# A change to a kernel

A Trainium2 kernel in raw Bass. Each change is traced through the code before it is run; then its result is given, and at the end why.

## The inputs

From the reference program:

~~~python
kernel_name = 'mk_adj_preln_d2_adj_512_3db684'
~~~

The reference program's inputs, by name, type and shape:

~~~text
x: float32 [4096, 512]
adj: float32 [4096, 4096]
L0_gnn_W: float32 [8, 512, 64]
L0_gnn_a_origin: float32 [8, 64]
L0_gnn_a_dst: float32 [8, 64]
L1_gnn_Wks: float32 [8, 512, 64]
L1_gnn_Wqs: float32 [8, 512, 64]
L1_gnn_Wvs: float32 [8, 512, 64]
L1_gnn_Wo: float32 [8, 64, 512]
~~~

## The kernel

This version passes the check below. Parts that the changes do not touch are left out, as marked.

~~~python
import concourse.bass as bass
from concourse import mybir
from contextlib import ExitStack
F32 = mybir.dt.float32
BF16 = mybir.dt.bfloat16
FP16 = mybir.dt.float16
FP8 = mybir.dt.float8e4
U8 = mybir.dt.uint8
U16 = mybir.dt.uint16
ALU = mybir.AluOpType
ACT = mybir.ActivationFunctionType
AX = mybir.AxisListType
RMAX = bass.bass_isa.ReduceOp.max
P = 128
N = 4096
D = 512
H = 8
HD = D // H
NT = N // P
FC = D // P
PAIRS = H // 2
BLK = 512
NB = N // BLK
TB = BLK // P
CH = 4
KC = NT // CH
CW = N // CH
# ... lines 28 to 44 left out
KB = 1024
def graph_layers(nc, x, adj, w0, a_dst, wk, wq, wv, wo, out):
    ctx = ExitStack()
    with ctx:
        def sb(name, shape, dt):
            return ctx.enter_context(nc.sbuf_tensor(name, shape, dt))
        def sem(name):
            return ctx.enter_context(nc.semaphore(name))
        adjt_dram = nc.dram_tensor("adjt_dram", [NT, P, N], U8, kind="Internal").ap()
        x1_dram = nc.dram_tensor("x1_dram", [N, D], F32, kind="Internal").ap()
        w_dram = nc.dram_tensor("w_dram", [4, P, 2 * FC * D], FP16, kind="Internal").ap()
        q_dram = nc.dram_tensor("q_dram", [NB, PAIRS, P, 2 * BLK], FP16, kind="Internal").ap()
        nodes = sb("nodes", [P, NT, D], F32)
        wide = sb("wide", [P, 96 * KB // 4], F32)
        work = sb("work", [P, 45568 // 4], F32)
        def part(region, at, nbytes, dt):
            return region[:, at // 4:(at + nbytes) // 4].bitcast(dt)
        hta = part(wide, 0, 4 * KB, F32).rearrange("p (b c n) -> p b c n", b=2, c=FC)
        ha = part(wide, 4 * KB, 8 * KB, F32).rearrange("p (b n) -> p b n", b=TB)
        w0_sb = part(wide, 12 * KB, 8 * KB, F32).rearrange("p (c n) -> p c n", c=FC)
        adst = part(wide, 20 * KB, 2 * KB, F32)
        prod = part(wide, 22 * KB, 4 * KB, F32).rearrange("p (b n) -> p b n", b=2)
        wf = part(wide, 28 * KB, 32 * KB, F32).rearrange("p (m n) -> p m n", m=4)
        wsplit = part(wide, 60 * KB, 32 * KB, FP16).rearrange("p (m s n) -> p m s n", m=4, s=2)
        emx = part(wide, 0, 96 * KB, BF16).rearrange("p (t s n) -> p t s n", t=NT, s=3)
        emx_pair = part(wide, 0, 96 * KB, FP16).rearrange("p (t s n) -> p t s n", t=NT, s=3)
        tall = part(work, 38 * KB, KB, F32).rearrange("p (t h) -> p t h", t=NT)
        expt = part(work, 39 * KB, KB, F32).rearrange("p (t h) -> p t h", t=NT)
        esplit = part(work, 40 * KB, 3 * KB // 2, BF16).rearrange("p (t s h) -> p t s h", t=NT, s=3)
        esplit_pair = part(work, 40 * KB, 3 * KB // 2, FP16).rearrange("p (t s h) -> p t s h", t=NT, s=3)
        erest = part(work, 42 * KB, KB, F32).rearrange("p (t h) -> p t h", t=NT)
        adjf = part(work, 0, 16 * KB, F32).rearrange("p (c n) -> p c n", c=CH)
        edges = part(work, 16 * KB, 4 * KB, BF16).rearrange("p (b n) -> p b n", b=2)
        packed = part(work, 20 * KB, 4 * KB, U16).rearrange("p (s n) -> p s n", s=HALVES)
        turned = part(work, 24 * KB, 12 * KB, U16).rearrange("p (b g n) -> p b g n", b=AB, g=NT // 2)
        turned_bytes = part(work, 24 * KB, 12 * KB, U8).rearrange("p (b n) -> p b n", b=AB)
        adjt_bytes = part(work, 24 * KB, 12 * KB, U8).rearrange("p (b g n w) -> p b g n w", b=AB, g=NT // 2, w=2)
        adjt = part(work, 24 * KB, 12 * KB, FP8).rearrange("p (b g n w) -> p b g n w", b=AB, g=NT // 2, w=2)
        xt = part(work, 36 * KB, 4 * KB, F32).rearrange("p (b n) -> p b n", b=2)
        att0 = part(work, 42 * KB, 2 * KB, F32)
        halves = part(work, 0, 8 * KB, FP16).rearrange("p (j s n) -> p j s n", j=TB, s=2)
        wq_sb = part(work, 24 * KB, 8 * KB, FP16).rearrange("p (s c n) -> p s c n", s=2, c=FC)
        wk_sb = part(work, 8 * KB, 8 * KB, FP16).rearrange("p (s c n) -> p s c n", s=2, c=FC)
        wv_sb = part(work, 16 * KB, 8 * KB, FP16).rearrange("p (s c n) -> p s c n", s=2, c=FC)
        wo_sb = part(work, 24 * KB, 8 * KB, FP16).rearrange("p (s c n) -> p s c n", s=2, c=FC)
# ... lines 90 to 95 stand in the diff
        mask_all = part(wide, 64 * KB, 16 * KB, U8).rearrange("p (t k n) -> p t k n", t=TB, k=NT)
        mask = part(wide, 64 * KB, 16 * KB, U8).rearrange("p (t g n w) -> p t g n w", t=TB, g=NT // 2, w=2)
        qs = [part(wide, at * KB, 2 * KB, FP16).rearrange("p (s n) -> p s n", s=2) for at in (92, 94, 80, 82)]
        own_prob = [part(wide, at * KB, 4 * KB, F32).rearrange("p (h n) -> p h n", h=2) for at in (84, 88)]
        last_values = part(wide, 84 * KB, 2 * KB, F32)
        xo_last = part(wide, 88 * KB, 4 * KB, F32).rearrange("p (b n) -> p b n", b=2)
        prob = part(work, 0, PB * 4 * KB, F32).rearrange("p (b h n) -> p b h n", b=PB, h=2)
        mask_float = part(wide, 64 * KB, 16 * KB, FP8).rearrange("p (t g n w) -> p t g n w", t=TB, g=NT // 2, w=2)
        pool_sum = part(work, 16 * KB, 4 * KB, F32).rearrange("p (h n) -> p h n", h=2)
        own_sum = part(work, 20 * KB, 4 * KB, F32).rearrange("p (h n) -> p h n", h=2)
        xo = part(work, 40 * KB, 4 * KB, F32).rearrange("p (b n) -> p b n", b=2)
        ot = part(work, 32 * KB, 8 * KB, F32).rearrange("p (r n) -> p r n", r=PAIRS)
        ot_pair = part(work, 32 * KB, 8 * KB, FP16).rearrange("p (r s n) -> p r s n", r=PAIRS, s=2)
        identf = sb("identf", [P, P], F32)
        identb = sb("identb", [P, P], BF16)
        headones = sb("headones", [P, P], BF16)
        onesf = sb("onesf", [P, P], F32)
        loops = sb("loops", [P, P], U8)
        blocker = part(work, 44 * KB, 256, BF16)
        vscale = part(work, 44 * KB + 256, 128, F32)
        stats = sb("stats", [P, TB, 6], F32)
        mv = sb("mv", [P, NT, 2], F32)
        mv1 = sb("mv1", [P, 2, 2], F32)
        mva = sb("mva", [P, TB, 2], F32)
        std = sb("std", [P, NT], F32)
        rstd = sb("rstd", [P, NT], F32)
# ... lines 122 to 132 left out
        nm2_two, nm2_max = ext[0:2, 0:2], ext[0:2, 2:3]
        nm2, nm2_all = small[:, 40:42], small[:, 42:44]
        s_prod, s_root, alpha, neg_shift = (small[:, k:k + 1] for k in (44, 45, 46, 47))
        bank = [ctx.enter_context(nc.psum_tensor(f"bank{i}", [P, BLK], F32)) for i in range(6, 8)]
        score = [ctx.enter_context(nc.psum_tensor(f"score{i}", [P, 2, BLK], F32)) for i in range(SB)]
        bank = [sc[:, e, :] for sc in score for e in range(2)] + [b[:, :] for b in bank]
# ... lines 139 to 155 left out
        adj_in = [sem(f"adj_in{c}") for c in range(CH)]
        c_cast, c_pack, c_first, c_mm, c_acc = (sem(n) for n in ("c_cast", "c_pack", "c_first", "c_mm", "c_acc"))
        turned_in = [[sem(f"turned_in{b}_{s}") for s in range(HALVES)] for b in range(AB)]
        blocker_ready, flipped, own_exp = sem("blocker_ready"), sem("flipped"), sem("own_exp")
# ... lines 160 to 164 left out
        wq_in, wk_in, wv_in, wo_in = (sem(n) for n in ("wq_in", "wk_in", "wv_in", "wo_in"))
# ... lines 166 to 168 left out
        d_h, d_h_hi, d_h_lo, d_v, d_vout = (sem(n) for n in ("d_h", "d_h_hi", "d_h_lo", "d_v", "d_vout"))
        ht_in = [sem(f"ht_in{u}") for u in range(2)]
        d_qk, d_hi, d_lo, d_sq, d_nrm, d_nmax = (sem(n) for n in ("d_qk", "d_hi", "d_lo", "d_sq", "d_nrm", "d_nmax"))
        q_out = [sem(f"q_out{r}") for r in range(PAIRS)]
        d_nm2_turned, d_nm2_max, d_nm2_sent = (sem(n) for n in ("d_nm2_turned", "d_nm2_max", "d_nm2_sent"))
        pool_back = sem("pool_back")
        exp_there = sem("exp_there")
        d_nm2, d_nm2_all, d_sprod, d_root, d_shift = (sem(n) for n in ("d_nm2", "d_nm2_all", "d_sprod", "d_root", "d_shift"))
        q_in = [sem(f"q_in{r}") for r in range(PAIRS)]
        mask_in = [sem(f"mask_in{c}") for c in range(CH)]
        s_ready, s_exp, p_masked, pv_done, den_done = (sem(n) for n in ("s_ready", "s_exp", "p_masked", "pv_done", "den_done"))
# ... lines 180 to 187 left out
        PRODUCTS = [(a, b, c) for c in range(FC) for a, b in ((0, 0), (0, 1), (1, 0))]
# ... lines 189 to 201 left out
        after = {20: 0, 22: 1, 26: 2, 28: 3}
# ... lines 203 to 209 left out
        assert all(at % TOGETHER == 1 for at, (kind, k) in enumerate(ring) if kind == "scores" and k % NT in OWN)
        def projected(g, idx, s):
            if idx < PAIRS:
                return keys[:, s, idx, bass.ds(g * BLK, BLK)]
            return qst[:, idx - PAIRS, s, :]
# ... lines 215 to 218 left out
        PACK_AT = {(NB - 4 + i // 3, 1 + i % 3): i for i in range(3 * CH - 1)}
        TURN_AT = {(NB - 3, 0): (0, 0), (NB - 3, 3): (0, 1), (NB - 2, 2): (1, 0), (NB - 1, 0): (1, 1), (NB - 1, 3): (2, 0)}
        def settled(engine):
            engine.sem_inc(waits_passed, 1)
        block = ctx.enter_context(nc.Block())
        @block.sync
        def _(sp):
            for r in range(PAIRS):
                sp.sem_inc(q_out[r], 16)
            for g in range(NB):
                sp.dma_start(nodes[:, g * TB:(g + 1) * TB, :].rearrange("p (a b) d -> p a b d", b=2),
                             x[g * BLK:(g + 1) * BLK, :].rearrange("(a p b) d -> p a b d", p=P, b=2)).then_inc(x_in[min(g, 2 * AHEAD)], 16)
                if g == 0:
                    for c in range(FC):
# ... lines 233 to 235 left out
            for m, w in enumerate((wq, wk, wv, wo)):
                for c in range(FC):
# ... lines 238 to 242 left out
            def load_adj(n, c):
                sp.wait_ge(c_cast, CH * n + c + 1)
# ... lines 245 to 255 left out
            def store_x1(t):
                sp.wait_ge(c_x1, 2 + t + 1)
                sp.dma_start(x1_dram[t * P:(t + 1) * P, :], nodes[:, t, :]).then_inc(x1_out if t < EARLY else x1_last_out, 16)
            for c in range(CH):
                load_adj(0, c)
            def store_split(m):
                sp.wait_ge(w_lo, m + 1)
                sp.dma_start(w_dram[m, :, :], wsplit[:, m, :, :].rearrange("p s n -> p (s n)")).then_inc(w_out, 16)
            store_split(0)
            store_split(1)
            for c in range(CH):
                load_adj(1, c)
            store_split(2)
            store_split(3)
            for n in range(2, AB + 1):
                for c in range(CH):
                    load_adj(n, c)
            load_x(0)
            load_x(1)
            def load_split(dst, m, s):
                sp.dma_start(dst.rearrange("p s c n -> p (s c n)"), w_dram[m, :, :]).then_inc(s, 16)
            def load_projections():
                sp.wait_ge(w_out, 16 * 4)
                sp.wait_ge(c_cast, CH + CH * NT)
                load_split(wk_sb, 1, wk_in)
                for b in range(AB):
                    for h in range(HALVES):
                        sp.wait_ge(turned_in[b][h], 16 * ((NT - 1 - b) // AB + 1))
                load_split(wv_sb, 2, wv_in)
# ... lines 285 to 291 stand in the diff
                    load_projections()
                store_adjt(t)
                if t + AB + 1 < NT:
                    for c in range(CH):
                        load_adj(t + AB + 1, c)
                if t == NT - 1:
                    sp.wait_ge(c_early, 1)
                    turn_rows(0)
                store_x1(t)
                if t + 2 < NT:
                    load_x(t + 2)
            sp.wait_ge(c_mm, 2 + NT)
            for b in range(AB):
                sp.wait_ge(adjt_out[b], 16 * ((NT - 1 - b) // AB + 1))
            load_split(wq_sb, 0, wq_in)
            def store_q(g, r):
                sp.wait_ge(d_lo, 2 + g * 8 + PAIRS + r + 1)
                settled(sp)
                sp.dma_start(q_dram[bass.ds(g, 1), r, :, :].rearrange("o p n -> (o p) n"),
                             qst[:, r, :, :].rearrange("p s n -> p (s n)")).then_inc(q_out[r], 16)
            def load_q(qb, r):
                sp.wait_ge(s_ready, STEPS * qb + NT * (r + 1))
                settled(sp)
                sp.dma_start(qs[r].rearrange("p s n -> p (s n)"),
                             q_dram[bass.ds(qb, 1), r, :, :].rearrange("o p n -> (o p) n")).then_inc(q_in[r], 16)
            def load_mask(qb, c):
                sp.wait_ge(p_masked, STEPS * qb + STEPS - NT + KC * (c + 1))
                settled(sp)
                sp.dma_start(mask_all[:, :, c * KC:(c + 1) * KC, :].rearrange("p t k n -> p t (k n)"),
                             adjt_dram[bass.ds(qb * TB, TB), :, c * CW:(c + 1) * CW].rearrange("t p n -> p t n")
                             ).then_inc(mask_in[c], 16)
            for g in range(NB - 1):
                if g:
                    sp.wait_ge(d_qk, 2 + 8 * g)
                turn_rows(g + 1)
                for r in range(PAIRS):
                    store_q(g, r)
# ... lines 329 to 338 stand in the diff
            load_q(0, 2)
            load_q(0, 3)
            sp.wait_ge(d_qk, 2 + 8 * NB)
            load_split(wo_sb, 3, wo_in)
            def load_block(qb):
                load_q(qb, 0)
                load_q(qb, 1)
                load_q(qb, 2)
                for c in range(CH - 1):
                    load_mask(qb, c)
                load_q(qb, 3)
                load_mask(qb, CH - 1)
            def load_x1(qb, r):
                sp.wait_ge(out_stored[r % 2], 16 * (2 * qb + r // 2 + 1))
                settled(sp)
                sp.dma_start(xo[:, r % 2, :], x1_dram[bass.ds(qb * BLK + r * P, P), :]).then_inc(xo_in[r % 2], 16)
            def store_out(qb, r):
                sp.wait_ge(out_ready, TB * qb + r + 1)
                settled(sp)
                sp.dma_start(out_rows[bass.ds(qb * (TB // 2) + r // 2, 1), r % 2, :, :].rearrange("o p d -> (o p) d"), xo[:, r % 2, :]).then_inc(out_stored[r % 2], 16)
            def finish_block(qb):
                load_x1(qb, 0)
                load_x1(qb, 1)
                store_out(qb, 0)
                load_x1(qb, 2)
# ... lines 364 to 386 left out
        def _(pool):
            nc.gpsimd.memset(identf[:, :], 0.0).then_inc(zeroed, 1)
            nc.gpsimd.memset(identb[:, :], 0.0).then_inc(zeroed, 1)
            nc.gpsimd.memset(onesf[:, :], 1.0).then_inc(consts_ready, 1)
            nc.gpsimd.memset(eps_c, EPS).then_inc(consts_ready, 1)
            nc.gpsimd.memset(esplit[:, :, 2, :], 0.0).then_inc(e_zero, 1)
            nc.gpsimd.memset(vscale[:, :], 1.0).then_inc(zeroed, 1)
            pool.wait_ge(zeroed, 3)
            for kt in OWN:
                nc.gpsimd.memset(vscale[:, kt:kt + 1], float(EDGE_BYTE)).then_inc(consts_ready, 1)
            for m in (identf, identb):
# ... lines 398 to 407 left out
            def low_rows(g):
                for j in range(TB):
# ... lines 410 to 412 left out
                    settled(pool)
                    nc.gpsimd.tensor_tensor(halves[:, j, 1, :], hd[:, j % 2, :], halves[:, j, 0, :], ALU.subtract).then_inc(d_h_lo, 1)
            def squares(g):
                for idx in range(8):
                    pool.wait_ge(d_hi, g * 8 + idx + 1)
                    pool.wait_ge(d_nrm, g * 8 + idx + 1)
                    high = projected(g, idx, 0)
                    nc.gpsimd.tensor_tensor(sq[:, idx % 2, :], high, high, ALU.mult).then_inc(d_sq, 1)
# ... lines 421 to 428 left out
            for qb in range(NB):
                for r in range(PAIRS):
                    pair = PAIRS * qb + r
                    for n in range(1, len(SHARED)):
                        k = r * NT + SHARED[n]
                        pool.wait_ge(p_masked, STEPS * (qb + 1) + k + 1)
                        if n == 1:
                            pool.wait_ge(sums_joined, pair + 1)
                            nc.gpsimd.tensor_tensor(pool_sum, prob[:, (shared_place(k) - 1) % PB, :, :],
                                                    prob[:, shared_place(k) % PB, :, :], ALU.add).then_inc(pool_added, 1)
                        else:
                            pool.wait_ge(pool_added, POOL_ADDS * (pair + 1) + n - 1)
                            nc.gpsimd.tensor_tensor(pool_sum, pool_sum, prob[:, shared_place(k) % PB, :, :], ALU.add).then_inc(pool_added, 1)
        @block.scalar
        def _(act):
            act.wait_ge(consts_ready, CONSTS)
            act.sem_inc(a_mx, 2)
            def std_a(g):
                act.wait_ge(aggr_done, TB * (g + 1))
                settled(act)
                nc.scalar.activation(std[:, bass.ds(g * TB, TB)], mv[:, bass.ds(g * TB, TB), 1], ACT.Sqrt, bias=eps_c).then_inc(std_done, 1)
            def norm_a(g, j):
# ... lines 451 to 454 left out
                nc.scalar.activation(ha[:, j, :], nodes[:, bass.ds(t, 1), :].rearrange("p o d -> p (o d)"), ACT.Relu,
                                     bias=nmr[:, bass.ds(t, 1)], scale=rstd[:, bass.ds(t, 1)]).then_inc(a_h, 1)
            def block_a(g, more_stats, more, weights=(), at=None):
                if more_stats:
                    std_a(g + AHEAD)
                for j in range(TB):
# ... lines 461 to 463 left out
                    if weights:
                        m = weights[j // 2]
                        if j % 2 == 0:
                            act.wait_ge(w_scale, 1)
                            nc.scalar.activation(wf[:, m, :], wf[:, m, :], ACT.Copy, scale=wscale[:, m:m + 1]).then_inc(w_scaled, 1)
# ... lines 469 to 472 left out
                    settled(act)
                    nc.scalar.copy(nodes[:, bass.ds(t, 1), :].rearrange("p o d -> p (o d)"), bank[2 + j % 2]).then_inc(a_mx, 1)
                    if (at, j) in TURN_AT:
                        turn(*TURN_AT[at, j])
            def turn(n, h):
                b = n % AB
                act.wait_ge(c_pack, CH * n + CH // HALVES * (h + 1))
# ... lines 480 to 501 left out
            with act.If(is_wide > 0):
                nc.scalar.activation(esplit[:, :, 0, :], expt, ACT.Copy, scale=E_TOP).then_inc(e_hi, 1)
                act.wait_ge(e_rest, 1)
                nc.scalar.copy(esplit[:, :, 1, :], erest).then_inc(e_mid, 1)
                for g in range(len(GROUPS) + 1):
                    if g < len(GROUPS):
                        a, b = GROUPS[g]
                        act.wait_ge(b_val, g + 1)
                        nc.scalar.copy(emx[:, a:b, 0, :], nodes[:, a:b, :]).then_inc(b_hi, 1)
                    if g == 1:
                        turn(2, 1)
                    if g >= 1:
                        a, b = GROUPS[g - 1]
                        act.wait_ge(b_rest, g)
                        nc.scalar.copy(emx[:, a:b, 1, :], nodes[:, a:b, :]).then_inc(b_mid, 1)
            with act.Else():
                nc.scalar.activation(esplit_pair[:, :, 0, :], expt, ACT.Copy, scale=E_TOP).then_inc(e_hi, 1)
                for g, (a, b) in enumerate(GROUPS):
                    act.wait_ge(b_val, g + 1)
                    nc.scalar.copy(emx_pair[:, a:b, 0, :], nodes[:, a:b, :]).then_inc(b_hi, 1)
                    if g == 1:
                        turn(2, 1)
            for n in range(AB, NT):
                for h in range(HALVES):
                    turn(n, h)
            act.wait_ge(c_mv, EARLY)
            nc.scalar.activation(std[:, 0:EARLY], mv[:, 0:EARLY, 1], ACT.Sqrt, bias=eps_c).then_inc(std_done, 1)
            act.sem_inc(d_vout, 2)
            def norm_tile(t, j):
                row = nodes[:, bass.ds(t, 1), :].rearrange("p o d -> p (o d)")
                nc.scalar.activation(halves[:, j, 0, :], row, ACT.Relu, bias=nmr[:, bass.ds(t, 1)], scale=rstd[:, bass.ds(t, 1)]).then_inc(d_h_hi, 1)
                act.wait_ge(d_h_lo, t + 1)
                settled(act)
                nc.scalar.activation(hd[:, j % 2, :], row, ACT.Relu, bias=nmr[:, bass.ds(t, 1)], scale=rstd[:, bass.ds(t, 1)]).then_inc(d_h, 1)
            act.wait_ge(nmr_done, NB + 1)
            act.wait_ge(c_cast, CH + CH * NT)
            act.wait_ge(c_mm, 2 + NT - 2)
            act.wait_ge(adjt_out[AB - 1], 16 * (NT // AB))
            for j in range(TB):
                norm_tile(j, j)
            act.wait_ge(c_mv, NT)
# ... lines 543 to 557 stand in the diff
                        act.wait_ge(q_out[idx - PAIRS], 16 * (g + 1))
                        act.wait_ge(d_sq, g * 8 + idx - 3)
# ... lines 560 to 571 stand in the diff
                if r == 0 and not first:
                    act.wait_ge(wo_done, TB * qb)
                act.wait_ge(pv_done, PB + STEPS * qb + (r + 1) * NT)
                nc.scalar.copy(ot[:, r, :], bank[6]).then_inc(o_copied, 1)
            def attention_high(qb, r):
                act.wait_ge(divided, PAIRS * qb + r + 1)
                nc.scalar.copy(ot_pair[:, r, 0, :], bank[7]).then_inc(ot_high, 1)
            def flip(qb, kt):
                act.wait_ge(mask_in[kt // KC], 16 * (qb + 1))
                nc.scalar.activation(mask[:, :, kt // 2, :, kt % 2], mask[:, :, kt // 2, :, kt % 2], ACT.Copy, bias=float(EDGE_BYTE), scale=-1.0).then_inc(flipped, 1)
            def exps(qb, first):
                for at, (kind, k) in enumerate(ring):
                    if kind == "output":
                        continue
                    if k + LEAD in OWN:
                        flip(qb, k + LEAD)
                    act.wait_ge(s_ready, STEPS * (qb + 1) + k + 1)
                    sc = score[at % SB][:, :, :]
                    if k % NT in OWN:
                        place = own_place(k)
                        used = own_tile(place - OB)
                        if place >= OB or not first:
                            act.wait_ge(pv_done, PB + STEPS * qb + used + 1)
                        nc.scalar.activation(own_prob[place % OB], sc, ACT.Exp, bias=neg_shift, scale=alpha).then_inc(own_exp, 1)
                    nc.scalar.activation(sc, sc, ACT.Exp, bias=neg_shift, scale=alpha).then_inc(s_exp, 1)
                    if k % NT == 1 and k > NT:
# ... lines 598 to 608 left out
            nc.scalar.copy(last_values, bank[6]).then_inc(o_copied, 1)
# ... lines 610 to 614 left out
        def _(dve):
# ... lines 616 to 619 left out
            dve.sem_inc(c_cast, CH)
            dve.sem_inc(c_acc, 2)
            dve.sem_inc(c_x1, 2)
            def stats_a(g):
                for j in range(TB):
                    t = g * TB + j
                    nc.vector.bn_stats(stats[:, j, :], nodes[:, bass.ds(t, 1), :].rearrange("p o d -> p (o d)")).then_inc(stats_done, 1)
                for j in range(TB):
                    t = g * TB + j
                    dve.wait_ge(stats_done, t + 1)
                    settled(dve)
                    nc.vector.bn_aggr(mva[:, j, :], stats[:, j, :]).then_inc(mva_done, 1)
                dve.wait_ge(mva_done, TB * (g + 1))
                nc.vector.tensor_copy(mv[:, bass.ds(g * TB, TB), :], mva[:, :, :]).then_inc(aggr_done, TB)
            def factors_a(g):
                cols = bass.ds(g * TB, TB)
                dve.wait_ge(std_done, g + 1)
                settled(dve)
                nc.vector.reciprocal(rstd[:, cols], std[:, cols]).then_inc(rstd_done, 1)
                dve.wait_ge(rstd_done, g + 1)
                settled(dve)
                nc.vector.scalar_tensor_tensor(out=nmr[:, cols], in0=mv[:, cols, 0], scalar=-1.0, in1=rstd[:, cols],
                                               op0=ALU.mult, op1=ALU.mult).then_inc(nmr_done, 1)
            def copy_ha(t, j):
                dve.wait_ge(a_tr, TB + t + 1)
                dve.wait_ge(a_mm, t + 1)
                nc.vector.tensor_copy(hta[:, j % 2, :, :], bank[j % 2].rearrange("p (c n) -> p c n", c=FC)).then_inc(a_ht, 1)
            def logits_a(t, j):
                dve.wait_ge(a_mx, 2 + t + 1)
                nc.vector.tensor_tensor(prod[:, j % 2, :], nodes[:, bass.ds(t, 1), :].rearrange("p o d -> p (o d)"),
                                        adst, ALU.mult).then_inc(a_prod, 1)
                nc.vector.tensor_reduce(mabs[:, bass.ds(t, 1)], nodes[:, bass.ds(t, 1), :].rearrange("p o d -> p (o d)"),
                                        AX.X, ALU.max, apply_absolute_value=True).then_inc(a_mabs, 1)
                dve.wait_ge(a_prod, t + 1)
                nc.vector.tensor_reduce(tall[:, bass.ds(t, 1), :].rearrange("p o h -> p (o h)"),
                                        prod[:, j % 2, :].rearrange("p (h d) -> p h d", h=H), AX.X, ALU.add).then_inc(a_t, 1)
            def block_a(g, more_stats, more, weights=(), at=None):
                if more_stats:
                    stats_a(g + AHEAD)
                for j in range(TB):
# ... lines 660 to 669 left out
                    if (at, j) in PACK_AT:
                        i = PACK_AT[at, j]
                        edges_of(i // CH, i % CH)
                        if i:
                            pack((i - 1) // CH, (i - 1) % CH)
            def edges_of(n, c):
                dve.wait_ge(adj_in[c], 16 * (n + 1))
                if CH * n + c >= 2:
                    dve.wait_ge(c_pack, CH * n + c - 1)
                nc.vector.tensor_scalar(edges[:, c % 2, :], adjf[:, c, :], 0.0, float(EDGE_BYTE), ALU.is_gt, ALU.mult).then_inc(c_cast, 1)
            def pack(n, c):
                h, at = c // (CH // HALVES), c % (CH // HALVES)
                if n and at == 0:
                    dve.wait_ge(turned_in[(n - 1) % AB][h], 16 * ((n - 1) // AB + 1))
                dve.wait_ge(c_cast, CH + CH * n + c + 1)
# ... lines 685 to 687 left out
            def pack_tile(n):
                for c in range(CH):
# ... lines 690 to 692 left out
                pack(n, CH - 1)
# ... lines 694 to 705 left out
            dve.wait_ge(w_in, 16 * 4 * FC)
# ... lines 707 to 730 left out
            edges_of(2, CH - 1)
# ... lines 732 to 745 left out
            def weigh(g):
                a, b = GROUPS[g]
                v = nodes[:, a:b, :].rearrange("p t (h d) -> p (t h) d", h=H)
                e = expt[:, a:b, :].rearrange("p t (h o) -> p (t h) o", o=1).broadcast_to([P, (b - a) * H, HD])
                nc.vector.scalar_tensor_tensor(out=v, in0=v, scalar=mx_scale, in1=e, op0=ALU.mult, op1=ALU.mult).then_inc(b_val, 1)
            def rest(g, high, out, done):
                a, b = GROUPS[g]
                nc.vector.tensor_tensor(out[:, a:b, :], nodes[:, a:b, :], high[:, a:b, 0, :], ALU.subtract).then_inc(done, 1)
# ... lines 754 to 757 left out
            with dve.If(is_wide > 0):
                pack(2, CH - 2)
                pack(2, CH - 1)
# ... lines 761 to 764 left out
                for g in range(len(GROUPS) + 1):
# ... lines 766 to 769 left out
                    if g < len(GROUPS):
                        weigh(g)
                        dve.wait_ge(b_hi, g + 1)
                        rest(g, emx, nodes, b_rest)
                    if g >= 1:
                        a, b = GROUPS[g - 1]
                        dve.wait_ge(b_mid, g)
                        nc.vector.tensor_tensor(emx[:, a:b, 2, :], nodes[:, a:b, :], emx[:, a:b, 1, :], ALU.subtract).then_inc(b_low, 1)
            with dve.Else():
# ... lines 779 to 783 left out
                pack(2, CH - 2)
                pack(2, CH - 1)
# ... lines 786 to 792 left out
            nc.vector.tensor_scalar(loops[:, :], identf[:, :], float(EDGE_BYTE), None, ALU.mult).then_inc(loops_ready, 1)
# ... lines 794 to 798 left out
            def finish_tile(t):
                u = t % 2
                dve.wait_ge(c_mm, 2 + t + 1)
                nc.vector.tensor_reduce(den8, bank[AB + t % AB][:, 0:3 * H].rearrange("p (s h) -> p h s", s=3), AX.X, ALU.add).then_inc(c_den, 1)
# ... lines 803 to 807 left out
                nc.vector.tensor_tensor(att0.rearrange("p (h d) -> p h d", h=H), bank[t % AB].rearrange("p (h d) -> p h d", h=H),
# ... lines 809 to 812 left out
                row = nodes[:, t, :]
# ... lines 814 to 820 left out
            dve.sem_inc(d_lo, 2)
# ... lines 822 to 836 left out
            def norms(g, idx):
                kind = 1 if idx < PAIRS else 0
                dve.wait_ge(d_nrm, 2 + g * 8 + idx + 1)
                nc.vector.tensor_reduce(norm_max[:, bass.ds(g * 8 + kind * PAIRS + idx % PAIRS, 1)],
                                        bank[6 + idx % 2], AX.X, ALU.max).then_inc(d_nmax, 1)
            with dve.Fori(0, NB) as g:
                for idx in range(8):
                    dve.wait_ge(d_hi, g * 8 + idx + 1)
                    settled(dve)
                    nc.vector.tensor_tensor(projected(g, idx, 1), bank[4 + idx % 2], projected(g, idx, 0), ALU.subtract).then_inc(d_lo, 1)
                    if idx >= 2:
                        norms(g, idx - 2)
# ... lines 849 to 851 left out
            for kind in range(2):
                nc.vector.tensor_reduce(nm2[:, kind:kind + 1],
                                        norm_max.rearrange("p (g k r) -> p k g r", g=NB, k=2)[:, kind, :, :],
                                        AX.XY, ALU.max).then_inc(d_nm2, 1)
            nc.vector.scalar_tensor_tensor(out=alpha, in0=wmax_all[:, 0:1], scalar=1.0 / (HD ** 0.5 * W_TOP * W_TOP),
                                           in1=wmax_all[:, 1:2], op0=ALU.mult, op1=ALU.mult).then_inc(d_alpha, 1)
            dve.wait_ge(d_nm2_turned, 1)
            nc.vector.tensor_reduce(nm2_max, bank[7][0:2, 0:P], AX.X, ALU.max).then_inc(d_nm2_max, 1)
            dve.wait_ge(d_nm2_max, 1)
            nc.vector.tensor_scalar(nm2_two, identf[0:2, 0:2], nm2_max, None, ALU.mult).then_inc(d_nm2_max, 1)
            dve.wait_ge(d_nm2_sent, 1)
            nc.vector.tensor_copy(nm2_all, bank[7][:, P:P + 2]).then_inc(d_nm2_all, 1)
# ... lines 864 to 872 left out
            def add_own(qb, k, sc):
                pair = PAIRS * qb + k // NT
                if k % NT == OWN[0]:
                    dve.wait_ge(den_done, pair + 1)
# ... lines 877 to 885 left out
            def invert(qb, r, j):
                if j == 0:
                    dve.wait_ge(den_done, 1 + PAIRS * qb + r + 1)
                part_of = bank[7][:, j * P:(j + 1) * P]
                nc.vector.reciprocal(part_of, part_of).then_inc(rden_done, 1)
            def divide(qb, r):
                dve.wait_ge(rden_done, TB * (PAIRS * qb + r + 1))
                dve.wait_ge(o_copied, 1 + PAIRS * qb + r + 1)
                nc.vector.tensor_tensor(bank[7], ot[:, r, :], bank[7], ALU.mult).then_inc(divided, 1)
            def attention_low(qb, r):
                dve.wait_ge(ot_high, PAIRS * qb + r + 1)
                nc.vector.tensor_tensor(ot_pair[:, r, 1, :], bank[7], ot_pair[:, r, 0, :], ALU.subtract).then_inc(ot_done, 1)
            def add_x1(qb, r, src):
                dve.wait_ge(wo_done, TB * qb + r + 1)
                dve.wait_ge(xo_in[r % 2], 16 * (2 * qb + r // 2 + 1))
                nc.vector.scalar_tensor_tensor(out=xo[:, r % 2, :], in0=src, scalar=out_over, in1=xo[:, r % 2, :],
                                               op0=ALU.mult, op1=ALU.add).then_inc(out_ready, 1)
            def masks(qb, first):
                for at, (kind, k) in enumerate(ring):
# ... lines 905 to 936 left out
            def divide_last(j):
# ... lines 938 to 940 left out
                nc.vector.tensor_tensor(last_values[:, cols], last_values[:, cols], bank[7][:, cols], ALU.mult).then_inc(last_divided, 1)
# ... lines 942 to 946 left out
            def add_x1_last(r):
# ... lines 948 to 952 left out
                rows = xo[:, r, :] if r < 2 else xo_last[:, r - 2, :]
                nc.vector.scalar_tensor_tensor(out=rows, in0=score[r // 2][:, r % 2, :], scalar=out_over, in1=rows,
# ... lines 955 to 965 left out
        def _(pe):
# ... lines 967 to 970 left out
            pe.sem_inc(d_v, 2)
            pe.sem_inc(d_qk, 2)
            pe.sem_inc(d_nrm, 2)
            pe.sem_inc(s_ready, STEPS)
            def transpose_a(t, j):
                pe.wait_ge(a_h, t + 1)
                pe.wait_ge(a_ht, t + 1)
                for c in range(FC):
                    last = nc.tensor.transpose(bank[j % 2][:, c * P:(c + 1) * P], ha[:, j % TB, c * P:(c + 1) * P], identf[:, :])
                last.then_inc(a_tr, 1)
            def block_a(g, more):
                for j in range(TB):
# ... lines 983 to 987 left out
                    for c in range(FC):
                        last = nc.tensor.matmul(bank[2 + j % 2], hta[:, j % 2, c, :], w0_sb[:, c, :], start=c == 0, stop=c == FC - 1)
                    last.then_inc(a_mm, 1)
            transpose_a(0, 0)
            transpose_a(1, 1)
            pe.wait_ge(w0_in, 16 * FC)
# ... lines 994 to 996 left out
            def gather(t, k, first, last_k, emx_parts, e_parts, parts):
                u = t % AB
                w = adjt[:, u, k // 2, :, k % 2]
                for s in range(parts):
                    nc.tensor.matmul(bank[u], w, emx_parts[:, k, s, :], start=first and s == 0, stop=last_k and s == parts - 1)
                return nc.tensor.matmul(bank[AB + u][:, 0:3 * H], w, e_parts[:, k, :, :].rearrange("p s h -> p (s h)"),
# ... lines 1003 to 1005 left out
            def attend_three(*how):
# ... lines 1007 to 1010 left out
                for g, (a, b) in enumerate(GROUPS + [(NT, NT)]):
                    if g < len(GROUPS):
                        pe.wait_ge(b_low, g + 1)
                    for t in range(AB):
# ... lines 1015 to 1019 left out
                        for k in keys_now:
                            if k % (NT // HALVES) == 0:
                                turned_there(t, k // (NT // HALVES))
                            last = gather(t, k, k == 0, k == NT - 1, *how)
                            if k == t // 2 * 2 + 1:
                                last.then_inc(c_first, 1)
                            if k == NT - 1:
                                last.then_inc(c_mm, 1)
            UNDER = range(64 // 3, 72 // 3)
            def attend(t, *how):
                pe.wait_ge(c_acc, 2 + t - AB + 1)
                for h in range(HALVES):
                    turned_there(t, h)
                a = t // 2
                order = [2 * a, 2 * a + 1] + [k for k in range(NT) if k // 2 != a]
                if t == NT - 1:
                    order = order[:2] + list(UNDER) + [k for k in order[2:] if k not in UNDER]
                for n, k in enumerate(order):
                    last = gather(t, k, n == 0, n == NT - 1, *how)
                    if n == 1:
                        last.then_inc(c_first, 1)
                    if t == NT - 1 and n == 1 + len(UNDER):
                        last.then_inc(c_early, 1)
                last.then_inc(c_mm, 1)
            def attend_all(*how):
                attend_three(*how)
                for t in range(AB, NT):
                    attend(t, *how)
            pe.wait_ge(b_flag, 1)
            is_wide = pe.value_load(wide_range[0:1, 0:1], min_val=0, max_val=1)
            with pe.If(is_wide > 0):
                attend_all(emx, esplit, 3)
            with pe.Else():
                attend_all(emx_pair, esplit_pair, 2)
            def norm(g, idx):
# ... lines 1055 to 1102 stand in the diff
                r, kt = k // NT, k % NT
                if kt == 0:
                    pe.wait_ge(q_in[r], 16 * (qb + 1))
                for n, (ks, s) in enumerate(((0, 0), (0, 1), (1, 0))):
                    for e in range(2):
                        rows = slice(e * HD, (e + 1) * HD)
                        last = nc.tensor.matmul(score[buf][:, e, :], keys[rows, ks, r, kt * P:(kt + 1) * P],
                                                qs[r][rows, s, :], start=n == 0, stop=n == 2 and kt not in OWN)
                if kt not in OWN:
                    last.then_inc(s_ready, 1)
            def block_out(qb, k, buf):
                r, kt = k // NT, k % NT
                if r == 0:
                    pe.wait_ge(flipped, len(OWN) * qb + OWN.index(kt) + 1)
                    settled(pe)
                for e in range(2):
                    for f in range(2):
                        cols = slice(f * HD, (f + 1) * HD)
                        last = nc.tensor.matmul(score[buf][cols, e, :], blocker[:, cols], mask_float[:, :, kt // 2, :, kt % 2], start=False, stop=True)
                last.then_inc(s_ready, 1)
            def output(qb, r, buf):
                pe.wait_ge(ot_done, 1 + PAIRS * (qb + 1))
                for n, (os, ws, c) in enumerate(PRODUCTS):
                    last = nc.tensor.matmul(score[buf][:, 0, :], ot_pair[:, c, os, r * P:(r + 1) * P], wo_sb[:, ws, c, :],
                                            start=n == 0, stop=n == len(PRODUCTS) - 1)
                last.then_inc(wo_done, 1)
            def values(qb, k):
# ... lines 1130 to 1139 left out
                for e in range(2):
                    last = nc.tensor.matmul(bank[6][e * HD:(e + 1) * HD, :],
                                            nodes[:, kt, (2 * r + e) * HD:(2 * r + e + 1) * HD],
                                            p[:, e, :], start=kt == 0, stop=kt == NT - 1)
                last.then_inc(pv_done, 1)
            def denominators(qb, r):
                pe.wait_ge(ot_done, PAIRS * qb + r + 1)
                pe.wait_ge(sums_joined, 1 + PAIRS * qb + r + 1)
                for e in range(2):
                    last = nc.tensor.matmul(bank[7][e * HD:(e + 1) * HD, :], onesf[:, 0:HD], own_sum[:, e, :], start=True, stop=True)
                last.then_inc(den_done, 1)
            def slot_free(qb, first, at):
                before, k = ring[at - SB]
                if before == "scores":
                    if at >= SB or not first:
                        pe.wait_ge(p_masked, STEPS * (qb + 1 if at >= SB else qb) + k + 1)
                elif not first:
                    pe.wait_ge(out_ready, TB * (qb - 1) + k + 1)
            def place(qb, first, at):
                kind, k = ring[at]
                if kind == "scores":
                    scores(qb, k, at % SB)
                elif not first:
                    output(qb - 1, k, at % SB)
            def gather(qb, first, at):
                kind, k = ring[at]
                if kind != "scores" or at < 0 and first:
                    return
                of = qb if at >= 0 else qb - 1
                values(of, k)
                if k % NT == SUM_UP and k > NT:
# ... lines 1171 to 1188 stand in the diff
                        gather(qb, first, a)
            attention(0, True)
            pe.wait_ge(wo_in, 16)
            for qb in range(1, NB):
                attention(qb, False)
            for at in range(-TOGETHER, 0):
                values(NB - 1, ring[at][1])
            def output_last(r, pairs):
                products = [p for p in PRODUCTS if p[2] in pairs]
                for n, (os, ws, c) in enumerate(products):
                    last = nc.tensor.matmul(score[r // 2][:, r % 2, :], ot_pair[:, c, os, r * P:(r + 1) * P], wo_sb[:, ws, c, :],
                                            start=n == 0 and c == 0, stop=n == len(products) - 1 and c == PAIRS - 1)
                return last
            def denominators_last(sums, first):
                for e in range(2):
                    last = nc.tensor.matmul(bank[7][e * HD:(e + 1) * HD, :], onesf[:, 0:HD], sums[:, e, :], start=first, stop=not first)
                return last
            pe.wait_ge(p_masked, STEPS * (NB + 1))
            pe.wait_ge(out_ready, TB * (NB - 1))
            pe.wait_ge(ot_done, PAIRS * NB)
            output_last(0, range(PAIRS - 1))
            denominators_last(own_sum, True)
            output_last(1, range(PAIRS - 1))
            pe.wait_ge(pool_added, POOL_ADDS * (PAIRS * NB + 1))
            denominators_last(pool_sum, False).then_inc(den_done, 1)
            output_last(2, range(PAIRS - 1))
# ... lines 1215 to 1235 left out
~~~

## The check

Each version is built for the chip and then run in the instruction-level simulator with its race detector on. The run must end, and the outputs must be finite and agree with the reference within bounds. A version can fail by a data race, a semaphore race, a deadlock, NaN or inf, wrong values, a read of memory that it has not written, or a refusal by the build. The simulator fills memory that was never written with NaN and refuses most reads of bytes that still belong to an earlier tile.

## Change 1, to the kernel above

~~~diff
--- before.py
+++ after.py
@@ -90,6 +90,9 @@
         hd = part(work, 32 * KB, 4 * KB, F32).rearrange("p (b n) -> p b n", b=2)
         keys = part(wide, 0, 64 * KB, FP16).rearrange("p (s r n) -> p s r n", s=2, r=PAIRS)
         htd = part(wide, 64 * KB, 16 * KB, FP16).rearrange("p (b s c n) -> p b s c n", b=2, s=2, c=FC)
+        htd_last = part(work, 36 * KB, 8 * KB, FP16).rearrange("p (s c n) -> p s c n", s=2, c=FC)
+        rows_turned = [htd_last if g == NB - 1 else htd[:, g % 2, :, :, :] for g in range(NB)]
+        LAST_BANKS = (2, 3, 4, 5)
         qst = part(wide, 80 * KB, 8 * KB, FP16).rearrange("p (r s n) -> p r s n", r=PAIRS, s=2)
         sq = part(wide, 88 * KB, 2 * KB, BF16).rearrange("p (b n) -> p b n", b=2)
         norm_max = part(wide, 90 * KB, 4 * NB * 8, F32)
@@ -285,7 +288,7 @@
             def turn_rows(g):
                 for j in range(TB):
                     sp.wait_ge(d_h_lo, 2 + g * TB + j + 1)
-                    sp.dma_start(htd[:, g % 2, :, :, j * P:(j + 1) * P].rearrange("p s c n -> p (s c) n"),
+                    sp.dma_start(rows_turned[g][:, :, :, j * P:(j + 1) * P].rearrange("p s c n -> p (s c) n"),
                                  halves[:, j, :, :].rearrange("p s n -> p (s n)"), transpose=True).then_inc(ht_in[g % 2], 16)
             for t in range(NT):
                 if t == NT - 2:
@@ -329,10 +332,11 @@
             for r in range(2):
                 sp.wait_ge(q_out[r], 16 * 2)
                 load_q(0, r)
+            sp.wait_ge(d_qk, 2 + 8 * (NB - 1))
+            for c in range(CH):
+                load_mask(0, c)
             for r in range(PAIRS):
                 store_q(NB - 1, r)
-            for c in range(CH):
-                load_mask(0, c)
             sp.wait_ge(d_sq, 4 + 8 * NB)
             for r in range(PAIRS):
                 sp.wait_ge(q_out[r], 16 * (NB + 1))
@@ -543,15 +547,12 @@
             nc.scalar.activation(std[:, EARLY:NT], mv[:, EARLY:NT, 1], ACT.Sqrt, bias=eps_c).then_inc(std_done, 1)
             act.wait_ge(x1_out, 16 * EARLY)
             act.wait_ge(nmr_done, NB + 2)
-            def project(g, last):
-                for j in range(TB):
-                    t = g * TB + j
-                    act.wait_ge(d_v, 2 + t + 1)
-                    settled(act)
-                    nc.scalar.activation(nodes[:, bass.ds(t, 1), :].rearrange("p o d -> p (o d)"), bank[2 + j % 2], ACT.Copy,
-                                         scale=vscale[:, bass.ds(t, 1)]).then_inc(d_vout, 1)
-                    if not last:
-                        norm_tile(t + TB, j)
+            def values_out(t, src):
+                act.wait_ge(d_v, 2 + t + 1)
+                settled(act)
+                nc.scalar.activation(nodes[:, bass.ds(t, 1), :].rearrange("p o d -> p (o d)"), src, ACT.Copy,
+                                     scale=vscale[:, bass.ds(t, 1)]).then_inc(d_vout, 1)
+            def keys_and_queries(g):
                 for idx in range(8):
                     act.wait_ge(d_qk, 2 + g * 8 + idx + 1)
                     if idx >= PAIRS:
@@ -560,12 +561,20 @@
                     settled(act)
                     nc.scalar.copy(projected(g, idx, 0), bank[4 + idx % 2]).then_inc(d_hi, 1)
             with act.Fori(0, NB - 1) as g:
-                project(g, False)
+                for j in range(TB):
+                    values_out(g * TB + j, bank[2 + j % 2])
+                    norm_tile((g + 1) * TB + j, j)
+                keys_and_queries(g)
+            keys_and_queries(NB - 1)
             act.wait_ge(x1_last_out, 16 * TB)
-            project(NB - 1, True)
+            for j in range(TB - 1):
+                values_out((NB - 1) * TB + j, bank[LAST_BANKS[j]])
             act.wait_ge(d_sprod, 1)
             nc.scalar.activation(s_root, s_prod, ACT.Sqrt).then_inc(d_root, 1)
             nc.scalar.activation(small[:, 57:58], eps_c, ACT.Exp).then_inc(exp_there, 1)
+            values_out(NT - 1, bank[LAST_BANKS[TB - 1]])
+            for r in range(PAIRS):
+                act.wait_ge(q_out[r], 16 * (NB + 1))
             act.wait_ge(d_shift, 1)
             act.sem_inc(o_copied, 1)
             def copy_attention(qb, r, first=False):
@@ -1055,48 +1064,71 @@
                 pe.wait_ge(d_sq, 4 + g * 8 + idx + 1)
                 pe.wait_ge(d_nmax, g * 8 + idx + 1)
                 nc.tensor.matmul(bank[6 + idx % 2], headones[:, :], sq[:, idx % 2, :], start=True, stop=True).then_inc(d_nrm, 1)
-            def project(g, u, i, first_block, last_block):
+            def largest_norms_turned():
+                pe.wait_ge(d_nm2, 2)
+                nc.tensor.transpose(bank[7][0:2, 0:P], nm2, identf[:, :]).then_inc(d_nm2_turned, 1)
+            def largest_norms_sent():
+                pe.wait_ge(d_nm2_max, 2)
+                nc.tensor.matmul(bank[7][:, P:P + 2], onesf[0:2, :], nm2_two, start=True, stop=True).then_inc(d_nm2_sent, 1)
+            def values_of(g, j, rows, to):
+                pe.wait_ge(d_vout, g * TB + j + 1)
+                for n, (hs, ws, c) in enumerate(PRODUCTS):
+                    last = nc.tensor.matmul(to, rows[:, hs, c, j * P:(j + 1) * P], wv_sb[:, ws, c, :],
+                                            start=n == 0, stop=n == len(PRODUCTS) - 1)
+                last.then_inc(d_v, 1)
+            def keys_or_queries_of(g, idx, rows, first_block):
+                w = wk_sb if idx < PAIRS else wq_sb
+                pair = idx % PAIRS
+                pe.wait_ge(d_lo, g * 8 + idx + 1)
+                if first_block and idx == PAIRS:
+                    pe.wait_ge(wq_in, 16)
+                for n, (ws, hs, c) in enumerate(PRODUCTS):
+                    last = nc.tensor.matmul(bank[4 + idx % 2], w[:, ws, c, pair * P:(pair + 1) * P], rows[:, hs, c, :],
+                                            start=n == 0, stop=n == len(PRODUCTS) - 1)
+                last.then_inc(d_qk, 1)
+            def project(g, u, i, first_block):
+                rows = htd[:, u, :, :, :]
                 pe.wait_ge(ht_in[u], 16 * TB * (i + 1))
                 if first_block:
                     pe.wait_ge(c_acc, 2 + NT - 1)
                 for j in range(TB):
-                    t = g * TB + j
-                    pe.wait_ge(d_vout, t + 1)
-                    for n, (hs, ws, c) in enumerate(PRODUCTS):
-                        last = nc.tensor.matmul(bank[2 + j % 2], htd[:, u, hs, c, j * P:(j + 1) * P], wv_sb[:, ws, c, :],
-                                                start=n == 0, stop=n == len(PRODUCTS) - 1)
-                    last.then_inc(d_v, 1)
+                    values_of(g, j, rows, bank[2 + j % 2])
                     if first_block and j == 0:
                         pe.wait_ge(c_acc, 2 + NT)
                     if not first_block and j < 2:
                         norm(g - 1, 6 + j)
                 for idx in range(8):
-                    w = wk_sb if idx < PAIRS else wq_sb
-                    pair = idx % PAIRS
-                    pe.wait_ge(d_lo, g * 8 + idx + 1)
-                    if first_block and idx == PAIRS:
-                        pe.wait_ge(wq_in, 16)
-                    for n, (ws, hs, c) in enumerate(PRODUCTS):
-                        last = nc.tensor.matmul(bank[4 + idx % 2], w[:, ws, c, pair * P:(pair + 1) * P], htd[:, u, hs, c, :],
-                                                start=n == 0, stop=n == len(PRODUCTS) - 1)
-                    last.then_inc(d_qk, 1)
+                    keys_or_queries_of(g, idx, rows, first_block)
                     if idx >= 2:
                         norm(g, idx - 2)
-                if last_block:
-                    norm(g, 6)
-                    norm(g, 7)
+            def project_last(g):
+                pe.wait_ge(ht_in[g % 2], 16 * TB * (g // 2 + 1))
+                for idx in range(8):
+                    keys_or_queries_of(g, idx, htd_last, False)
+                    norm(g - 1 if idx < 2 else g, (idx - 2) % 8)
+                for j in range(TB):
+                    if j >= 2:
+                        pe.wait_ge(d_lo, 2 + 8 * g + 6 + j - 1)
+                    values_of(g, j, htd_last, bank[LAST_BANKS[j]])
+                    if j == 0:
+                        norm(g, 6)
+                        norm(g, 7)
+                    if j == 1:
+                        largest_norms_turned()
+                    if j == 2:
+                        largest_norms_sent()
             for s in (wv_in, wk_in):
                 pe.wait_ge(s, 16)
-            project(0, 0, 0, True, False)
-            project(1, 1, 0, False, False)
+            project(0, 0, 0, True)
+            project(1, 1, 0, False)
             with pe.Fori(1, NB // 2 - 1) as i:
-                project(2 * i, 0, i, False, False)
-                project(2 * i + 1, 1, i, False, False)
-            project(NB - 2, 0, NB // 2 - 1, False, False)
-            project(NB - 1, 1, NB // 2 - 1, False, True)
+                project(2 * i, 0, i, False)
+                project(2 * i + 1, 1, i, False)
+            project(NB - 2, 0, NB // 2 - 1, False)
+            project_last(NB - 1)
             pe.sem_inc(pv_done, PB)
             pe.sem_inc(den_done, 1)
-            pe.wait_ge(d_vout, 2 + NT)
+            pe.wait_ge(d_vout, 2 + NT - 2)
             pe.wait_ge(d_lo, 2 + 8 * NB)
             pe.wait_ge(blocker_ready, 1)
             def scores(qb, k, buf):
@@ -1171,18 +1203,13 @@
                     denominators(of, k // NT - 1)
                 elif k == SUM_UP and not first:
                     denominators(of - 1, PAIRS - 1)
-            def largest_norms():
-                pe.wait_ge(d_nm2, 2)
-                nc.tensor.transpose(bank[7][0:2, 0:P], nm2, identf[:, :]).then_inc(d_nm2_turned, 1)
-                pe.wait_ge(d_nm2_max, 2)
-                nc.tensor.matmul(bank[7][:, P:P + 2], onesf[0:2, :], nm2_two, start=True, stop=True).then_inc(d_nm2_sent, 1)
             def attention(qb, first):
                 for at in range(0, len(ring), TOGETHER):
                     for a in range(at, at + TOGETHER):
                         slot_free(qb, first, a)
                         place(qb, first, a)
                     if first and at == 0:
-                        largest_norms()
+                        pe.wait_ge(d_vout, 2 + NT)
                     if ring[at + 1][0] == "scores" and ring[at + 1][1] % NT in OWN:
                         block_out(qb, ring[at + 1][1], (at + 1) % SB)
                     for a in range(at - TOGETHER, at):
~~~

### Trace

1. The diff, hunk by hunk.
 - Views: `htd_last` at work 36–44 KB; `rows_turned` chooses it for g = NB-1; `LAST_BANKS` is (2, 3, 4, 5).
 - `turn_rows`: the destination becomes `rows_turned[g]`; `ht_in[g % 2]` is kept.
 - SP: `load_mask(0, c)` (wide 64–80 KB, `mask_in`) moves before the last `store_q`, behind `d_qk >= 2 + 8 * (NB - 1)`.
 - ACT: `project` is split; the last block does keys and queries first, then values from `LAST_BANKS`; tile 31 comes after `exp_there`; new waits on `q_out`.
 - PE: helpers are split out; `project_last` is added; the wait before `scores` drops to `d_vout >= 2 + NT - 2`.
 - `attention`: `largest_norms()` is replaced by `pe.wait_ge(d_vout, 2 + NT)`.

2. Who else owns work 36–44 KB? `xt` (36–40), `tall`, `expt`, `esplit`, `erest` and `att0` come earlier; `ot[2..3]` (36–40) and `xo` (40–44) come later. `hd` ends at 36 KB and `blocker` starts at 44 KB, so neither overlaps. The transposes into it come from `turn_rows(7)`, which waits `d_h_lo >= 2 + 28 + j + 1`. Those rows come from `norm_tile(28..31)`, issued by ACT after `act.wait_ge(c_mv, NT)` and the `nmr_done` wait. SP itself waited `c_mm >= 2 + NT`, so PE has finished `esplit`. The earlier owners are finished.

3. Later owners of those bytes. `ot` is written by `copy_attention` after `pv_done`, which PE increments in attention, after `project_last` in program order; the PSUM page of the Trainium skill says matmuls start and complete in program order. `xo` is written by `load_x1` within `finish_block(0)`. Could that DMA run before tile 31's values have read `htd_last`? The call lines are left out. However, `store_out(0, 0)` needs output work that PE does in `attention(1)`, and that needs block 1's queries from `load_block(1)`. So `load_block(1)` must be ahead of it on SP, and its first wait is `s_ready >= STEPS + NT`. With `pe.sem_inc(s_ready, STEPS)` that means block 0 scores, which follow all the values on PE. `load_x1` is therefore behind them.

4. Shape and counts of the transposes. `htd[:, g % 2, :, :, :]` and `htd_last` are both [p, s, c, n], so the slice and `"p s c n -> p (s c) n"` fit both. `turn_rows(7)` adds the fourth set to `ht_in[1]`: 4 × 64 = 256. `project_last(7)` waits 16 * 4 * (7 // 2 + 1) = 256, the full total. `turn_rows(7)` is issued after `d_qk >= 50`, so block 5's wait on the same semaphore is past.

5. Masks now land in the bytes of `htd` while block 7 runs. `d_qk` starts at 2, so 2 + 56 = 58 means block 6's idx 7 has completed; PE order puts all reads of blocks 5 and 6 before it. Block 7 no longer writes or reads `htd`: `project_last` uses `htd_last` throughout. SP had already waited on all of `adjt_out`, so the DRAM source is there. No reader is left in 64–80 KB.

6. PE in `project_last`, first trips. idx 0 waits `d_lo >= 57`, 55 real, so block 6's idx 6 has left bank 4. Then `norm(6, 6)`; idx 1 then `norm(6, 7)`. Could DVE be stuck before this? Its block 6 lows are all issued before the norms 6 and 7 of that block, and it needs only these two `d_nrm`. idx 2 waits 59, which is block 7's idx 0 low: DVE reaches it once `norm(6, 7)` is done, and ACT supplies `d_hi` from `keys_and_queries(7)` without needing any block 7 value. Then `norm(7, 0)`, and at idx 7 `norm(7, 5)`. ACT's idx 4..7 wait `q_out >= 128`: 16 initial plus 7 stores, done by `store_q(6, r)`. No cycle appears.

7. Values of the last block, with `d_vout` starting at 2.
 - j=0 waits 29, so tiles 0..26 are out; tile 26 was bank 2's last user.
 - j=1 waits 30, so tile 27 has left bank 3.
 - j=2 waits `d_lo >= 2 + 56 + 6 + 1` = 65, 63 real, so idx 6 has left bank 4, ACT's copy having preceded DVE's subtract through `d_hi`.
 - j=3 waits 66, so idx 7 has left bank 5. The d_vout waits 31 and 32 need tiles 28 and 29.
 ACT gives 28, 29, 30 straight after the keys, with `x1_last_out` from stores SP issued in its tile loop. They read banks 2, 3, 4, matching PE.

8. Norm turn and send inside `project_last`. After j=0 come `norm(7, 6)` and `norm(7, 7)`, fed by Pool squares that need only `d_hi` and earlier `d_nrm`. `largest_norms_turned` waits `d_nm2 >= 2`, which DVE reaches after its loop over the blocks; bank 7 is then read out. `largest_norms_sent` waits `d_nm2_max >= 2`, after DVE read `bank[7][0:2, 0:P]`. Its output columns P..P+1 are read by `nm2_all`; later denominators wait on `sums_joined`, from DVE afterwards. The transpose and the two-partition matmul are the same operands as before.

9. ACT tail: is there a circle between tile 31 and the shift? ACT waits `d_sprod`, which needs `d_nm2_sent`, issued by PE before j=3. Then `d_root`, `exp_there`, then tile 31, waiting `d_v >= 34`; of `d_vout` PE j=3 needs only 32, given by tile 29. The new `q_out >= 144` waits need the NB stores, whose SP waits are on `d_lo` and `d_qk`. All run forward. These waits also protect qst bytes 84–88 KB before `own_prob` writes.

10. Scores starting with `d_vout >= 32`. That means tiles 28 and 29 have left banks 2 and 3. Slots at=0 and at=1 write banks 0–3. Banks 4 and 5 belong to slot 2 and are still being read for tiles 30 and 31. With `TOGETHER` = 2, slot 2 comes after the wait `d_vout >= 34` at at == 0. The definition of `TOGETHER` is left out; `block_out` handles only `ring[at + 1]` per group, and the assert places OWN scores at `at % TOGETHER == 1`, which fits 2. In the first group `gather` returns for negative slots, so no tile of `nodes` is read before the full wait.

11. Other bytes now held longer: `wv_sb` (work 16–24 KB) is read by the late values. Its next owners `pool_sum` and `own_sum` are written after scores and exps. `wo_sb` overlays `wq_sb`, which the late values do not read; its load waits `d_qk >= 66`, all keys and queries done.

12. Weighing. Every new overlap met a wait whose count is exact. The riskiest access is `scores` and the late values sharing banks 2–5, closed by `d_vout` 32 and then 34, with the hidden `TOGETHER` as residual doubt; next is `xo` over `htd_last`, closed by `s_ready` in `load_block(1)`. The forecast is a pass.

Verdict before the run: it passes the check (chance of passing: 86 in 100).

### Result

The version passed the check. It also gave the right result on a Trainium2 chip.

## Why change 1 passed

A near version failed with a data race:

~~~text
RaceCondition: Single-core race (core 0)
WRITE(wide) without proper synchronization with prior op READ(wide) that updates q_out2 to 144, but this WRITE only waited on q_out2 >= 128. The prior op is SDMA packets on HWDGE queue of SP (qSPDynamicHW) engines 0,1,2,3,4,5,6,7,8,9,10,11,12,13,14,15 (#328 on engine 0).
Prior Instruction I-743 :  SP DMACopy out=[dt.float16@q_dram_set+3932160:[[1024, 128], [1, 1024]]] in=[dt.float16@wide_set+43008:[[49152, 128], [1, 1024]]] queue=qSPDynamicHW mode=Copy oob_is_err=True cce_op=AluOpType.bypass single_packet=False ant_dge_precooked=True  update:S[q_out2]+=16
[cut]
~~~

From that version to this one:

~~~diff
--- before.py
+++ after.py
@@ -574,4 +574,6 @@
             nc.scalar.activation(small[:, 57:58], eps_c, ACT.Exp).then_inc(exp_there, 1)
             values_out(NT - 1, bank[LAST_BANKS[TB - 1]])
+            for r in range(PAIRS):
+                act.wait_ge(q_out[r], 16 * (NB + 1))
             act.wait_ge(d_shift, 1)
             act.sem_inc(o_copied, 1)
~~~

The easiest break is ACT's `own_prob` write over `qst`. `own_prob` starts at wide 84 and 88 KB, 4 KB each; `qst[:, 2]` and `qst[:, 3]` occupy 84–86 and 86–88 KB. The last `store_q` DMAs still read those bytes. The closing lines are `for r in range(PAIRS):` with `act.wait_ge(q_out[r], 16 * (NB + 1))`, that is 144: 16 initial plus eight stores.

The near version lacks exactly these two lines. Its message names I-743, reading `wide_set+43008` in fp16, which is byte 86016, 84 KB: pair 2. The write "only waited on q_out2 >= 128", and 128 is the `16 * (g + 1)` wait of `keys_and_queries(NB - 1)`. The message is cut before the writer; it is likely the first `Exp` into `own_prob[0]`.

Before change 1 the last `store_q` calls preceded `load_mask(0, c)`, and `flip` waits on `mask_in`. That likely protected the bytes, because the Trainium skill's DMA page says the semaphore write lands after earlier writes of that SDMA engine. Moving the masks ahead of the stores removed it.

The deciding rule, from the message and that DMA page: a DMA's source may be overwritten by a compute engine only after a wait that covers the whole DMA; here that is the store's full count of 144, and 128 does not cover the eighth store.

The trace in hindsight. Step 9 holds the deciding fact: the new `q_out >= 144` waits "protect qst bytes 84–88 KB". Step 9 lists only `d_lo` and `d_qk` for SP, though `load_mask` now also puts `p_masked` waits ahead of the last stores; the starting increments are left out, and the pass settles that no hang follows. Step 12 ranked banks 2–5 as riskiest and did not name the `qst` overlap. Step 3 rested on left-out calls of `load_block` and `finish_block`, step 10 on the left-out `TOGETHER`, and steps 6 and 8 on left-out DVE lines; the simulator found no race or hang there.

To carry over. When a change moves DMA loads ahead of stores on one queue, look for a consumer of the loads that overwrites a store's source, and check that it comes after a wait that covers the whole store, such as one for the store's own full count.
